# A change to a kernel

A Trainium2 kernel in raw Bass. Each change is traced through the code before it is run; then its result is given, and at the end why.

## The inputs

From the reference program:

~~~python
kernel_name = 'mk_decoder_postln_d1_seqx_r4_299f48'
~~~

The reference program's inputs, by name, type and shape:

~~~text
x: float32 [8, 512, 256]
ctx_1024: float32 [8, 64, 256]
L0_attn_ln_g: float32 [256]
L0_attn_ln_b: float32 [256]
L0_attn_W_in: float32 [1024, 256]
L0_attn_conv_w: float32 [512, 4]
L0_attn_conv_b: float32 [512]
L0_attn_W_x: float32 [48, 512]
L0_attn_W_dt: float32 [512, 16]
L0_attn_dt_bias: float32 [512]
L0_attn_A_log: float32 [512, 16]
L0_attn_D: float32 [512]
L0_attn_W_out: float32 [256, 512]
L0_xattn_Wq: float32 [256, 256]
L0_xattn_Wk: float32 [256, 256]
L0_xattn_Wv: float32 [256, 256]
L0_xattn_gru_wih: float32 [768, 256]
L0_xattn_gru_whh: float32 [768, 256]
L0_xattn_gru_bih: float32 [768]
L0_xattn_gru_bhh: float32 [768]
L0_xattn_slot_norm_w: float32 [256]
L0_xattn_input_norm_w: float32 [256]
L0_ffn_W_fc: float32 [1024, 256]
L0_ffn_W_proj: float32 [256, 1024]
~~~

## The kernel

This version passes the check below. Parts that the changes do not touch are left out, as marked.

~~~python
from contextlib import ExitStack
import numpy as np
import concourse.bass as bass
from concourse import mybir
F32 = mybir.dt.float32
BF16 = mybir.dt.bfloat16
ALU = mybir.AluOpType
ACT = mybir.ActivationFunctionType
AX = mybir.AxisListType
P = 128
BATCH, L, E = 8, 512, 256
DIN, NS, DTR, KC = 512, 16, 16, 4
M = 64
F = 4 * E
NI = 3
ET, DT, FT, TT = E // P, DIN // P, F // P, L // P
BC = 2 * NS
PAIRS = NS // 2
GROUPS = DT * PAIRS
LAG = 2
# ... lines 21 to 27 stand in the diff
    one, beta = np.float32(THRESHOLD), np.float32(BETA)
    def spikes(y):
        mem, n = np.float32(0.0), 0
        for _ in range(STEPS):
            mem = beta * mem + y - one * np.float32(mem > one)
            n += int(mem > one)
        return n
    points = []
    for n in range(STEPS):
        low, high = (int(np.float32(y).view(np.uint32)) for y in (0.0, 4.0))
        while high - low > 1:
            mid = (low + high) // 2
            low, high = (mid, high) if spikes(np.uint32(mid).view(np.float32)) <= n else (low, mid)
# ... lines 41 to 45 left out
for _name, _n in (("conv_w", DT * KC), ("conv_b", DT), ("dt_bias", DT), ("A_log", DT * NS), ("D", DT),
# ... lines 47 to 49 left out
NCOLS = _at
COUNTS = """
next_stat next_aggr next_ve next_rs next_norm next_full xnT_ready u_full pre_full upad_zero uacc_ready conv_step uth_ready u_ready
z_full zth_ready sz_ready sp_abs sp_exp sp_ln dt_ready dtu_ready da_zero yt_ready yback_full
bc_kept bc_out cb_in0 cb_in1 cb_in2 cb_in3 cb_in4 cb_in5 cb_in6 cb_in7 b_in0 b_in1 b_in2 da_ready mul_done scan_done hc_done hsum_done ypost_done yz_done
op_half op_full res_done post_stat post_aggr post_ve post_rs post_norm post_full hT_loaded
# ... lines 56 to 62 stand in the diff
    with ExitStack() as ctx:
        def sb(name, shape, dt=F32):
            return ctx.enter_context(nc.sbuf_tensor(name, shape, dt))
        def ps(name, shape):
            return ctx.enter_context(nc.psum_tensor(name, shape, F32))
        w_in = sb("w_in", [P, ET, 2 * DIN])
        w_x = sb("w_x", [P, DT, P])
        w_dt = sb("w_dt", [P, P])
        w_out = sb("w_out", [P, DT, E])
        whh = sb("whh", [P, ET, 3 * E])
        wvih = sb("wvih", [P, ET, 3 * E])
        mqk = sb("mqk", [P, ET, E])
        w_fc = sb("w_fc", [P, ET, F])
        w_pr = sb("w_pr", [P, FT, E])
        cols = sb("cols", [P, NCOLS])
        neg_a = sb("neg_a", [P, DT * NS])
        half_b = sb("half_b", [P, 6])
        half_d = sb("half_d", [P, DT])
        g_scale = sb("g_scale", [P, ET])
        ident = sb("ident", [P, P])
# ... lines 83 to 95 stand in the diff
        yv = reg_y
        xin = sb("xin", [P, TT, E])
        u2 = sb("u2", [P, DT, L])
        sz = sb("sz", [P, DT, L])
# ... lines 100 to 106 stand in the diff
        x2 = sb("x2", [P, TT, E])
        x2_old = sb("x2_old", [P, TT, E])
        x2T = sb("x2T", [P, ET, L])
        xs = sb("xs", [P, 4, 2 * L])
        tr, tz, zh, nn = (xs[:, j, :] for j in range(4))
        one_z = dtu[:, 0:2, :].rearrange("p c t -> p (c t)")
        y_sb = sb("y_sb", [P, 2 * L])[:]
        reg_m = sb("reg_m", [P, 4 * L])
        mem, acc = reg_m[:, 0:2 * L], reg_m[:, 2 * L:4 * L]
        hid = reg_m[:].rearrange("p (f t) -> p f t", t=L)
        xres = tr.rearrange("p (i e) -> p i e", e=E)
        cnt = sb("cnt", [P, 2 * L], BF16)[:]
        sc = sb("sc", [M, L])
        ex = sb("ex", [2 * M, L])
        sums = sb("sums", [2 * M, 2])
        rc = sb("rc", [P, TT])
        rt = sb("rt", [M, L])
        gT = sb("gT", [P, ET, M])
        pnT = sb("pnT", [P, ET, M])
        vw = sb("vw", [2 * M, 3 * P])
        ctxt = sb("ctxt", [M, E])
# ... lines 128 to 133 stand in the diff
        px = ps("px", [P, 2, L])
        g_banks = (px[:, 0, :], px[:, 1, :], pb[:, 3, :])
# ... lines 136 to 141 stand in the diff
        late_weights_in = ctx.enter_context(nc.semaphore("late_weights_in"))
        weights_in = ctx.enter_context(nc.semaphore("weights_in"))
        consts_done = ctx.enter_context(nc.semaphore("consts_done"))
        params_done = ctx.enter_context(nc.semaphore("params_done"))
        setup_full = ctx.enter_context(nc.semaphore("setup_full"))
        setup_copied = ctx.enter_context(nc.semaphore("setup_copied"))
        a_done = ctx.enter_context(nc.semaphore("a_done"))
        arrived = ctx.enter_context(nc.semaphore("arrived"))
        resumed = ctx.enter_context(nc.semaphore("resumed"))
        go = ctx.enter_context(nc.semaphore("go"))
        def col(name, j):
            return cols[:, COLS[name].start + j:COLS[name].start + j + 1]
# ... lines 154 to 156 left out
        wih = xs[:, 2:4, :].rearrange("p a t -> p (a t)")[:, 0:ET * 3 * E].rearrange("p (k n) -> p k n", k=ET)
        def pair(half, q):
            return bc_dram[half, 2 * q:2 * q + 2, :].rearrange("n t -> (n t)").partition_broadcast(P)
        def k_rows(w):
            return w.rearrange("(k p) n -> p k n", p=P)
        loads = [(cols, cols_d), (w_in, k_rows(w_inT)), (w_x, k_rows(w_xT)), (w_dt, w_dtT)]
# ... lines 163 to 169 stand in the diff
            eng.wait_ge(go, nxt)
            eng.sem_inc(resumed, 1)
        def iterations(eng, body):
            for i in range(3):
                body(i, True, i >= 1, i >= 2, False)
            with eng.Fori(3, BATCH) as i:
                body(i, True, True, True, True)
            for i in range(BATCH, BATCH + 3):
                body(i, False, i == BATCH, i <= BATCH + 1, True)
        SLOTS = GROUPS + LAG + 1
        SPIKE_AT = spike_points()
        SPIKE_OPS = STEPS + 1
        UPS = FT // 2
        def chunk_end(g):
# ... lines 184 to 234 stand in the diff
                        slot_step(*step, back=chunks_back(position) if mamba else 0, spikes=spikes, mamba=mamba)
                    else:
                        slot_step(*step, spikes=spikes, ffn=ffn, mamba=mamba)
        @block.sync
        def _(sp_):
            sp_.dma_start(xin[:], tokens(x, 0)).then_inc(first_x_in, 16)
# ... lines 241 to 250 left out
            def store_out(i):
                sp_.wait_ge(s["out_norm"], TT)
                sp_.dma_start(tokens(out, i - 3), acc.rearrange("p (i e) -> p i e", e=E)).then_inc(s["out_store"], 16)
            def body(i, mamba, slots, ffn, spikes):
                waits = []
                if mamba:
# ... lines 257 to 261 left out
                    sp_.wait_ge(s["bc_kept"], 1)
                    for half in range(2):
                        sp_.dma_start(bc_dram[half], xp[Q * half + DTR:Q * (half + 1), :]).then_inc(s["bc_out"], 16)
# ... lines 265 to 278 left out
                if mamba:
                    if slots:
                        sp_.wait_ge(s["h_done"], NI)
                    else:
                        sp_.wait_ge(s["scan_done"], GROUPS)
# ... lines 284 to 293 left out
        def _(pool):
# ... lines 295 to 301 left out
            def rstd(name):
                pool.wait_ge(s[f"{name}_ve"], 1)
                pool.tensor_tensor(stats[name][3][:], stats[name][2][:], mhalf[:], ALU.pow).then_inc(s[f"{name}_rs"], 1)
# ... lines 305 to 307 left out
            def slot_step(step, k=0, j=0, back=0, ffn=False, spikes=False, mamba=False):
# ... lines 309 to 311 left out
                elif step == "keep":
                    pool.wait_ge(s["z_ready"], 2 * k + 1)
                    pool.tensor_tensor(zh, tz, hT[:].rearrange("p a t -> p (a t)"), ALU.mult).then_inc(s["zh_done"], 1)
                elif step == "cand":
                    pool.wait_ge(s["n_ready"], ET * (k + 1))
                    pool.wait_ge(s["z_ready"], 2 * k + 2)
                    pool.tensor_tensor(nn, nn, one_z, ALU.mult).then_inc(s["nz_done"], 1)
# ... lines 319 to 321 left out
                elif (step, k) == ("final", 1):
                    rstd("x2")
                elif step == "out_stats":
                    rstd("out")
                elif step == "next_stats":
                    rstd("next")
                elif step == "dt":
                    step_size(k)
            def step_size(c):
                pool.wait_ge(s["sp_ln"], c + 1)
# ... lines 332 to 338 stand in the diff
                    pool.wait_ge(s["conv_step"], (KC - 1) * DT)
                    pool.memset(d_a[:, :, :, 0:1], 0.0).then_inc(s["da_zero"], 1)
                    step_size(0)
                filler("dt")
                for g in range(SLOTS):
                    if mamba and g < GROUPS:
                        q = g % PAIRS
                        pool.wait_ge(s["scan_done"], g + 1)
                        pool.wait_ge(s[f"cb_in{q}"], 16)
                        pool.tensor_tensor(h[:, g % HR], h[:, g % HR], cb[:, 2 * q:2 * q + 2], ALU.mult).then_inc(s["hc_done"], 1)
                    if mamba and chunk_end(g) is not None:
                        c = chunk_end(g)
                        pool.wait_ge(s["ypost_done"], c + 1)
                        pool.tensor_tensor(yv[:, c], yv[:, c], sz[:, c], ALU.mult).then_inc(s["yz_done"], 1)
                    filler(g)
                if mamba:
                    pool.wait_ge(s["scan_done"], GROUPS)
# ... lines 356 to 360 left out
        def _(pe):
# ... lines 362 to 374 left out
            def next_transposes():
                pe.wait_ge(s["next_norm"], TT)
# ... lines 377 to 392 left out
            def slot_step(step, k=0, j=0, back=0, ffn=False, spikes=False, mamba=False):
# ... lines 394 to 436 left out
                elif step == "gate_h":
                    if j == 1 and k == 0 and mamba:
                        pe.wait_ge(s["sp_abs"], DT)
# ... lines 440 to 445 left out
                elif step == "gate_x":
                    if j == 0:
                        pe.wait_ge(s["an_done"], k + 1)
                    rows = slice((j % 2) * M, (j % 2 + 1) * M)
                    pe.matmul(gate_bank[j], vw[rows, (j // 2) * P:(j // 2 + 1) * P], ex[rows], start=False, stop=True).then_inc(s["x_full"], 1)
# ... lines 451 to 455 left out
                elif step == "cand_x":
                    if j == 0:
                        pe.wait_ge(s["v1_done"], ET * (k + 1))
                    rows = slice(j * M, (j + 1) * M)
                    pe.matmul(cand_bank[j], vw[rows, 2 * P:3 * P], ex[rows], start=False, stop=True, skip_group_check=True).then_inc(s["x_full"], 1)
# ... lines 461 to 464 left out
                elif step == "final":
                    if k == 0:
                        pe.wait_ge(s["h_done"], NI)
                        for i2 in range(TT):
                            for e in range(ET):
                                o = (i2 % 2) * E + e * P
                                mm = pe.transpose(px[:, i2 // 2, o:o + P], hT[:, e, i2 * P:(i2 + 1) * P], ident[:])
                        mm.then_inc(s["x_full"], 1)
                    if k == 2:
                        pe.wait_ge(s["x2_norm"], TT)
                        for e in range(ET):
                            for i2 in range(TT):
                                mm = pe.transpose(px[:, e, i2 * P:(i2 + 1) * P], x2[:, i2, e * P:(e + 1) * P], ident[:])
                            mm.then_inc(s["x_full"], 1)
            def x_proj():
                pe.wait_ge(s["u_ready"], DT)
                for c in range(DT):
                    mm = pe.matmul(pb[:, 2, :], w_x[:, c], u2[:, c], start=(c == 0), stop=(c == DT - 1))
                mm.then_inc(s["pre_full"], 1)
            def dt_proj():
# ... lines 485 to 491 stand in the diff
                mm.then_inc(s["z_full"], 1)
            def out_proj(c):
                for i2 in range(TT):
                    mm = pe.matmul(pb[:, i2, 0:E], yv[:, c, i2 * P:(i2 + 1) * P], w_out[:, c], start=(c == 0), stop=(c == DT - 1))
                    if c == DT - 1:
# ... lines 497 to 499 left out
            def unit_start(half, name, j, back, mamba):
                reads = reads_before(half, name, j) if mamba else reads_before(half, name, j) - 1
                if reads > 0:
                    pe.wait_ge(s["unit_read"], reads)
                if back:
                    pe.wait_ge(s["ypost_done"], back)
            def ffn_up(half, j, back, mamba):
                unit_start(half, "up", j, back, mamba)
                f = half * UPS + j
                for e in range(ET):
                    mm = pe.matmul(unit_bank(half, "up", j, mamba), w_fc[:, e, f * P:(f + 1) * P], x2T[:, e], start=(e == 0), stop=(e == ET - 1))
                mm.then_inc(s["f_full"], 1)
            def ffn_down(half, i2, back, mamba):
                unit_start(half, "down", i2, back, mamba)
                pe.wait_ge(s["f_sq"], UPS * (half + 1))
                bank = unit_bank(half, "down", i2, mamba)
                for j in range(UPS):
                    mm = pe.matmul(bank[:, (i2 % 2) * E:(i2 % 2 + 1) * E], hid[:, j, i2 * P:(i2 + 1) * P], w_pr[:, half * UPS + j],
                                   start=(j == 0), stop=(j == UPS - 1))
                mm.then_inc(s["fd_full"], 1)
# ... lines 520 to 527 stand in the diff
                        mm = pe.matmul(py[:, cols_], h[:, g % HR, j, cols_], ident[:], is_transpose=True,
                                       start=(q == 0 and j == 0 and i2 == 0), stop=(q == PAIRS - 1 and j == 1), skip_group_check=True)
                mm.then_inc(s["hsum_done"], 1)
            def y_back(c, reads):
                if reads:
                    pe.wait_ge(s["unit_read"], reads)
                pe.wait_ge(s["yt_ready"], c + 1)
                for i2 in range(TT):
                    mm = pe.transpose(pc[:, i2 * P:(i2 + 1) * P], yv[:, c, i2 * P:(i2 + 1) * P], ident[:])
# ... lines 537 to 543 stand in the diff
                        z_proj(c)
                filler("z")
                filler("u")
                if mamba:
                    x_proj()
                filler("x")
                if mamba:
                    pe.wait_ge(s["sz_ready"], DT)
                    dt_proj()
                filler("dt")
                for g in range(SLOTS):
                    if mamba:
                        if chunk_end(g) is not None:
                            y_back(chunk_end(g), reads_before_slot(g) if ffn else 0)
                        if LAG <= g < GROUPS + LAG:
                            hsum(g - LAG)
                        if g == MERGE_SLOT and not slots:
                            merge_weights()
                    filler(g)
                if mamba:
                    pe.wait_ge(s["scan_done"], GROUPS)
                    pe.wait_ge(s["yz_done"], DT - 1)
# ... lines 566 to 568 left out
                if mamba:
                    pe.wait_ge(s["yz_done"], DT)
                    out_proj(DT - 1)
                if mamba:
                    next_transposes()
                    pe.wait_ge(s["res_done"], TT)
                    u_proj(0)
                    u_proj(1)
                    pe.wait_ge(s["post_norm"], TT)
# ... lines 578 to 588 left out
        def _(act):
            def merge_weights():
                act.wait_ge(setup_full, 1)
                act.activation(mqk[:], px[:, :, 0:E], ACT.Copy).then_inc(setup_copied, 1)
                for e1 in range(ET):
                    act.wait_ge(setup_full, 2 + e1)
                    act.activation(wvih[:, e1, :].rearrange("p (j n) -> p j n", n=384), px[:, :, 0:384], ACT.Copy).then_inc(setup_copied, 1)
            act.wait_ge(weights_in, 16 * len(loads))
            act.activation(neg_a[:], cols[:, COLS["A_log"]], ACT.Exp).then_inc(a_done, 1)
            def next_copies():
                for e in range(ET):
                    act.wait_ge(s["next_full"], e + 1)
                    act.activation(xnT[:, e], (pc, py)[e][:], ACT.Identity, scale=col("ln_g", e), bias=col("ln_b", e)).then_inc(s["xnT_ready"], 1)
            def u_copies(j):
                act.wait_ge(s["u_full"], j + 1)
                act.activation(upad[:, j, KC - 1:], pb[:, j, :], ACT.Copy)
                act.activation(u2[:, j], pb[:, j, :], ACT.Identity, scale=col("conv_w", j * KC + KC - 1),
                               bias=col("conv_b", j)).then_inc(s["uacc_ready"], 1)
            next_copies()
            act.wait_ge(s["upad_zero"], 1)
# ... lines 609 to 615 stand in the diff
                    if k == 1:
                        act.wait_ge(s["x_full"], 1)
                        for e in range(ET):
                            act.activation(pnT[:, e], px[:, 0, e * M:(e + 1) * M], ACT.Copy, scale=col("input_w", e)).then_inc(s["pnT_ready"], 1)
                    if k == 2:
                        act.wait_ge(s["x_full"], 2)
                        for e in range(ET):
                            act.activation(gT[:, e], px[:, 1, e * M:(e + 1) * M], ACT.Copy, scale=g_scale[:, e:e + 1]).then_inc(s["g_ready"], 1)
                    if k == 3:
                        for j in range(2):
                            act.wait_ge(s["x_full"], 3 + j)
                            act.activation(vw[j * M:(j + 1) * M], px[0:M, j, 0:384], ACT.Copy).then_inc(s["vw_ready"], 1)
                    return
                f0 = 4 + XR * k
                if step == "sq":
# ... lines 631 to 633 left out
                elif step == "norm":
# ... lines 635 to 637 left out
                    act.activation(rt[:], px[M:2 * M, 0, :], ACT.Ln, scale=1.0 / E, bias=rms_eps[M:2 * M, :]).then_inc(s["lnss_done"], 1)
                    act.wait_ge(s["lnss_done"], k + 1)
                    act.activation(rt[:], rt[:], ACT.Exp, scale=-0.5).then_inc(s["rsb_done"], 1)
                elif step == "score":
                    act.wait_ge(s["sc_done"], k + 1)
                    for half in (slice(0, M), slice(M, 2 * M)):
                        act.activation(ex[half], sc[:], ACT.Exp, bias=small[:, 4:5], accum_out=sums[half, 0:1]).then_inc(s["ex_done"], 1)
                elif step == "gate_x":
                    act.wait_ge(s["x_full"], f0 + 4 + j)
                    act.activation(xs[:, j // 2, (j % 2) * L:(j % 2 + 1) * L], gate_bank[j], ACT.Tanh, scale=0.5,
                                   bias=half_b[:, j:j + 1]).then_inc(s["trz_ready"], 1)
                elif step == "reset":
                    act.wait_ge(s["trz_ready"], 4 * k + 2)
                    act.activation(tr, tr, ACT.Copy, scale=0.5, bias=0.5).then_inc(s["r_ready"], 1)
                elif step == "keep":
                    act.wait_ge(s["trz_ready"], 4 * k + 4)
                    act.activation(one_z, tz, ACT.Copy, scale=-0.5, bias=0.5)
                    act.activation(tz, tz, ACT.Copy, scale=0.5, bias=0.5).then_inc(s["z_ready"], 2)
                elif step == "up":
                    if spikes and k == 0 and j == 0:
                        act.wait_ge(s["out_norm"], TT)
                    if spikes and k == 0 and j == 2:
                        act.wait_ge(s["out_store"], 16)
                    act.wait_ge(s["f_full"], UPS * k + j + 1)
                    act.activation(hid[:, j], unit_bank(k, step, j, mamba), ACT.Relu).then_inc(s["unit_read"], 1)
                    act.wait_ge(s["unit_read"], reads_before(k, "up", j) + 1)
                    act.activation(hid[:, j], hid[:, j], ACT.Square).then_inc(s["f_sq"], 1)
                elif step == "down" and k == 0 and j % 2:
                    act.wait_ge(s["fd_full"], j + 1)
                    act.activation(y_sb[:, (j // 2) * L:(j // 2 + 1) * L], unit_bank(k, step, j, mamba), ACT.Copy).then_inc(s["unit_read"], 1)
                elif step == "keep_x2":
# ... lines 669 to 675 stand in the diff
                    for c in range(1, DT):
                        act.activation(sp[:, c], sp[:, c], ACT.Ln, bias=1.0).then_inc(s["sp_ln"], 1)
                elif step == "cand":
                    for j in range(ET):
                        act.wait_ge(s["x_full"], f0 + 10 + j)
                        act.activation(nn[:, j * L:(j + 1) * L], cand_bank[j], ACT.Tanh,
                                       bias=col("bih", 4 + j)).then_inc(s["n_ready"], 1)
                elif step == "final" and k == 3:
                    for e in range(ET):
                        act.wait_ge(s["x_full"], 4 + XR * NI + 2 + e)
# ... lines 686 to 692 stand in the diff
                    act.activation(dtu[:, j], u2[:, j], ACT.Tanh, scale=0.5).then_inc(s["uth_ready"], 1)
# ... lines 694 to 703 stand in the diff
                    z_tanh(2)
                    u_tanh(0)
                    u_tanh(1)
                    z_tanh(3)
                filler("z")
                if mamba:
                    u_tanh(2)
                    u_tanh(3)
                filler("u")
                if mamba or slots:
# ... lines 714 to 720 stand in the diff
                    act.wait_ge(s["sp_abs"], 1)
# ... lines 722 to 729 stand in the diff
                    if g == 0:
# ... lines 731 to 740 stand in the diff
                        if g == 0:
                            decay(0)
                        if g + 1 < GROUPS:
                            decay(g + 1)
                        if g > LAG and (g - LAG) % PAIRS == PAIRS - 1:
                            c = (g - LAG) // PAIRS
                            act.wait_ge(s["hsum_done"], PAIRS * (c + 1))
                            act.wait_ge(s["dt_ready"], DT)
                            act.activation(yv[:, c], py[:], ACT.Copy).then_inc(s["yt_ready"], 1)
                        if g == MERGE_SLOT and not slots:
                            merge_weights()
                    filler(g)
                filler("end")
                if mamba:
                    next_copies()
                    act.wait_ge(s["upad_zero"], 1)
                    u_copies(0)
                    u_copies(1)
                    if slots:
                        act.wait_ge(s["x_full"], 4 + XR * NI + 1)
                    for e in range(ET):
                        act.wait_ge(s["post_full"], e + 1)
                        act.activation(hT[:, e], px[:, e, :], ACT.Copy).then_inc(s["hT_loaded"], 1)
# ... lines 764 to 768 left out
        def _(dve):
            def norm_stats(name, src):
                st, mv, var, _ = stats[name]
                for i2 in range(TT):
                    dve.bn_stats(st[:, i2], src[:, i2]).then_inc(s[f"{name}_stat"], 1)
                dve.wait_ge(s[f"{name}_stat"], TT)
                for i2 in range(TT):
                    dve.bn_aggr(mv[:, i2], st[:, i2]).then_inc(s[f"{name}_aggr"], 1)
                dve.wait_ge(s[f"{name}_aggr"], TT)
                dve.tensor_scalar(var[:], mv[:, :, 1], LN_EPS, None, ALU.add).then_inc(s[f"{name}_ve"], 1)
            def norm_apply(name, src, dst):
                _, mv, _, rstd = stats[name]
                dve.wait_ge(s[f"{name}_rs"], 1)
                for i2 in range(TT):
                    dve.tensor_scalar(dst[:, i2], src[:, i2], mv[:, i2, 0:1], rstd[:, i2:i2 + 1], ALU.subtract,
                                      ALU.mult).then_inc(s[f"{name}_norm"], 1)
            dve.wait_ge(first_x_in, 16)
            norm_stats("next", xin)
            norm_apply("next", xin, xn)
# ... lines 788 to 790 left out
            dve.tensor_scalar(neg_a[:], neg_a[:], -1.0, None, ALU.mult)
            dve.tensor_tensor(half_b[:], cols[:, COLS["bih"]], cols[:, COLS["bhh"]], ALU.add).then_inc(params_done, 1)
            dve.wait_ge(params_done, 1)
            dve.tensor_scalar(half_b[:], half_b[:], 0.5, None, ALU.mult)
            dve.tensor_scalar(half_d[:], cols[:, COLS["D"]], 0.5, None, ALU.mult)
            dve.tensor_scalar(g_scale[:], cols[:, COLS["slot_w"]], SCALE, None, ALU.mult)
            dve.tensor_scalar(w_x[:], w_x[:], 0.5, None, ALU.mult).then_inc(params_done, 1)
            dve.wait_ge(params_done, 2)
            dve.tensor_scalar(w_x[:, :, DTR:Q], w_x[:, :, DTR:Q], 0.5, None, ALU.mult)
            meet(dve, 1)
            def slot_step(step, k=0, j=0, back=0, ffn=False, spikes=False, mamba=False):
                if step == "spike":
                    spike(k)
# ... lines 804 to 811 stand in the diff
                elif step == "down" and k == 1 and j % 2:
                    half = y_sb[:, (j // 2) * L:(j // 2 + 1) * L]
                    dve.wait_ge(s["unit_read"], reads_before(k, step, j))
                    dve.wait_ge(s["fd_full"], TT + j + 1)
                    dve.tensor_tensor(half, half, unit_bank(k, step, j, mamba), ALU.add).then_inc(s["unit_read"], 1)
                elif step == "next_stats":
                    dve.wait_ge(s["xin_load"], 16)
                    norm_stats("next", xin)
                if step == "ctx":
                    if k == 0:
                        dve.wait_ge(s["c_sq"], 1)
                        dve.tensor_scalar(small[:, 1:2], small[:, 0:1], 1.0 / E, RMS_EPS, ALU.mult, ALU.add).then_inc(s["c_ve"], 1)
                    return
                f0 = 4 + XR * k
                if step == "score":
                    dve.wait_ge(s["rsb_done"], k + 1)
                    dve.tensor_tensor_reduce(out=sc[:], in0=px[0:M, 0, :], in1=rt[:], scale=1.0, scalar=-3.0e38, op0=ALU.mult, op1=ALU.max,
                                             accum_out=small[:, 3:4]).then_inc(s["mx_done"], 1)
                    dve.wait_ge(s["mx_done"], k + 1)
                    dve.tensor_scalar(small[:, 4:5], small[:, 3:4], -1.0, None, ALU.mult).then_inc(s["sc_done"], 1)
# ... lines 832 to 834 left out
                elif step == "recol":
                    dve.wait_ge(s["x_full"], f0 + 2)
                    dve.tensor_scalar(rc[:], px[:, 0, 0:TT], RMS_EPS, None, ALU.add).then_inc(s["cs_eps"], 1)
                    dve.wait_ge(s["cs_eps"], k + 1)
                    dve.reciprocal(rc[:], rc[:]).then_inc(s["rc_done"], 1)
                elif step == "renorm":
                    dve.wait_ge(s["x_full"], f0 + 3)
                    dve.scalar_tensor_tensor(ex[:], ex[:], sums[:, 1:2], px[:, 0, :], ALU.mult, ALU.mult).then_inc(s["an_done"], 1)
                elif step == "hold":
                    dve.wait_ge(s["r_ready"], k + 1)
                    for j2 in range(ET):
                        dve.wait_ge(s["x_full"], f0 + 8 + j2)
                        dve.scalar_tensor_tensor(cand_bank[j2], cand_bank[j2], col("bhh", 4 + j2), tr[:, j2 * L:(j2 + 1) * L], ALU.add,
                                                 ALU.mult).then_inc(s["v1_done"], 1)
                elif step == "final":
                    x2v = x2[:].rearrange("p i e -> p (i e)")
                    if k == 0:
                        if ffn:
                            dve.wait_ge(s["x2_kept"], 1)
# ... lines 854 to 858 left out
                    if k == 1:
                        norm_apply("x2", x2, x2)
            def spike(n):
                if n:
                    dve.wait_ge(s["spike"], n)
                if n == 0:
                    ins = dve.tensor_scalar(cnt, y_sb, SPIKE_AT[0], None, ALU.is_gt)
                elif n < STEPS:
                    ins = dve.scalar_tensor_tensor(cnt, y_sb, SPIKE_AT[n], cnt, ALU.is_gt, ALU.add)
                else:
                    dve.scalar_tensor_tensor(mem, cnt, 1.0 / STEPS, x2_old[:].rearrange("p i e -> p (i e)"), ALU.mult,
                                             ALU.add).then_inc(s["out_res"], 1)
# ... lines 871 to 880 stand in the diff
                filler("start")
                if mamba:
                    for c0 in (0, 2):
                        for t in range(KC - 1):
                            for c in (c0, c0 + 1):
                                if t:
                                    dve.wait_ge(s["conv_step"], 3 * c0 + 2 * t + c - c0 - 1)
                                dve.scalar_tensor_tensor(u2[:, c], upad[:, c, t:t + L], col("conv_w", c * KC + t), u2[:, c],
                                                         ALU.mult, ALU.add).then_inc(s["conv_step"], 1)
                filler("z")
                if mamba:
                    for c in range(DT):
                        dve.wait_ge(s["uth_ready"], c + 1)
                        dve.scalar_tensor_tensor(u2[:, c], dtu[:, c], 1.0, u2[:, c], ALU.add, ALU.mult).then_inc(s["u_ready"], 1)
                    for c in range(DT):
                        gate(c)
                filler("x")
                filler("dt")
                def step_input(c):
                    dve.wait_ge(s["dt_ready"], c + 1)
                    dve.tensor_tensor(pb[:, 0, :], dt[:, c], u2[:, c], ALU.mult).then_inc(s["dtu_ready"], 1)
                def mul(g):
                    c = g // PAIRS
                    dve.wait_ge(s[f"b_in{g % HB}"], 16 * (g // HB + 1))
                    if g % PAIRS == 0:
# ... lines 906 to 913 stand in the diff
                    dve.wait_ge(s["da_ready"], g + 1)
# ... lines 915 to 921 stand in the diff
                        if g == 0:
                            step_input(0)
# ... lines 924 to 929 stand in the diff
                            mul(g + 1)
                        if chunk_end(g) is not None:
                            c = chunk_end(g)
                            dve.wait_ge(s["yback_full"], c + 1)
                            dve.scalar_tensor_tensor(yv[:, c], u2[:, c], half_d[:, c:c + 1], pc[:], ALU.mult, ALU.add).then_inc(s["ypost_done"], 1)
                        if g == MERGE_SLOT and not slots:
                            dve.wait_ge(late_weights_in, 16 * len(late_loads))
                            dve.tensor_scalar(w_out[:], w_out[:], 0.5, None, ALU.mult)
                    filler(g)
                filler("end")
                if mamba:
                    dve.wait_ge(s["op_half"], 1)
                    norm_apply("next", xin, xn)
                    dve.wait_ge(s["xres_load"], 16)
                    for i2 in range(TT):
                        dve.wait_ge(s["op_full"], i2 + 1)
                        dve.scalar_tensor_tensor(xres[:, i2], xres[:, i2], 2.0, pb[:, i2, 0:E], ALU.mult, ALU.add).then_inc(s["res_done"], 1)
                    dve.wait_ge(s["res_done"], TT)
# ... lines 948 to 953 left out
def kernel(**inputs):
# ... lines 955 to 957 left out
    def rows(a, n):
# ... lines 959 to 985 left out
~~~

## The check

Each version is built for the chip and then run in the instruction-level simulator with its race detector on. The run must end, and the outputs must be finite and agree with the reference within bounds. A version can fail by a data race, a semaphore race, a deadlock, NaN or inf, wrong values, a read of memory that it has not written, or a refusal by the build. The simulator fills memory that was never written with NaN and refuses most reads of bytes that still belong to an earlier tile. The race detector takes semaphore waits and drains, with what follows from them, as order. Queue order serves between TensorE's matmuls and transposes, except in the row-tile case below; on another engine it does not order a compute instruction's write after an earlier compute instruction's read, whatever the distance. It also counts as data races, when nothing orders them, two engines on one PSUM bank and 32-partition quadrant, reads included; two matmuls from different row tiles of one tiling mode into one bank and quadrant; and two Pool instructions in which different Q7 cores both read or both write the same 16 partitions, the cores being counted from each operand's start partition. A wait on an engine's compute instruction covers its earlier compute instructions. Most reads of SBUF or PSUM bytes last written under another tensor's name are refused, padding included.

## Change 1, to the kernel above

~~~diff
--- before.py
+++ after.py
@@ -21,7 +21,8 @@
 SCALE = float(E) ** -0.5
 LN_EPS, RMS_EPS = 1e-5, 1e-6
 BETA, THRESHOLD, STEPS = 0.9, 1.0, 5
-HR = 3
+HR = 4
+DR = 3
 HB = 3
 Q = 32
 def spike_points():
@@ -56,7 +57,7 @@
 c_sq c_ve c_rs c_norm x_full pnT_ready g_ready vw_ready sq_ready lnss_done rsb_done mx_done sc_done ex_done
 rz_done cs_eps rc_done an_done trz_ready r_ready z_ready zh_done v1_done n_ready nz_done h_done
 xs_done x2_stat x2_aggr x2_ve x2_rs x2_norm x2T_ready
-f_full unit_read f_sq fd_full spike x2_kept out_res out_stat out_aggr out_ve out_rs out_norm
+f_full unit_read f_sq fd_full spike x2_kept out_res out_stat out_aggr out_ve out_rs out_shift out_norm
 xin_load xres_load ctx_load out_store
 """.split()
 def decoder_layer(nc, bc_dram, x, ctx_in, cols_d, w_inT, w_xT, w_dtT, w_outT, wq_d, wk_d, wv_d, wihT, whhT, w_fcT, w_prT, out):
@@ -83,13 +84,14 @@
         ones = sb("ones", [P, M])
         mhalf = sb("mhalf", [P, TT])
         rms_eps = sb("rms_eps", [P, 1])
-        reg_a = sb("reg_a", [P, 2060 + HR * 1024])
+        reg_a = sb("reg_a", [P, (DR + HR) * 1024])
         reg_y = sb("reg_y", [P, DT, L])
         upad = reg_a[:, 0:2060].rearrange("p (c t) -> p c t", c=DT)
-        d_a = reg_a[:, 0:2048].rearrange("p (s n t) -> p s n t", s=2, n=2)
-        h = reg_a[:, 2060:].rearrange("p (s n t) -> p s n t", s=HR, n=2)
-        h2 = reg_a[:, 2060:].rearrange("p (s t) -> p s t", s=HR)
-        d_a2 = reg_a[:, 0:2048].rearrange("p (s t) -> p s t", s=2)
+        d_a = reg_a[:, 0:DR * 1024].rearrange("p (s n t) -> p s n t", s=DR, n=2)
+        h = reg_a[:, DR * 1024:].rearrange("p (s n t) -> p s n t", s=HR, n=2)
+        h2 = reg_a[:, DR * 1024:].rearrange("p (s t) -> p s t", s=HR)
+        d_a2 = reg_a[:, 0:DR * 1024].rearrange("p (s t) -> p s t", s=DR)
+        xp = h2[:, HR - 1, 0:L]
         xn = reg_y[:, 0:2, :].rearrange("p a (b e) -> p (a b) e", e=E)
         xnT = reg_y[:, 2:4, :]
         sp = reg_y
@@ -100,7 +102,6 @@
         dt = sb("dt", [P, DT, L])
         dtu = sb("dtu", [P, DT, L])
         cb = sb("cb", [P, NS, L])
-        xp = sb("xp", [P, L])
         bb = sb("bb", [P, HB, 2, L])
         x1 = sb("x1", [P, TT, E])
         hT = sb("hT", [P, ET, L])
@@ -128,6 +129,7 @@
         small = sb("small", [M, 8])
         stats = {n: (sb(f"{n}_st", [P, TT, 6]), sb(f"{n}_mv", [P, TT, 2]), sb(f"{n}_var", [P, TT]),
                      sb(f"{n}_rstd", [P, TT])) for n in ("next", "post", "x2", "out")}
+        shift = sb("shift", [P, TT])
         pb = ps("pb", [P, 4, L])
         py = ps("py", [P, L])
         pc = ps("pc", [P, L])
@@ -136,6 +138,7 @@
         gate_bank = (g_banks[1], g_banks[2], g_banks[0], g_banks[1])
         cand_bank = (g_banks[2], g_banks[0])
         XR = 11
+        dt_banks = (pb[:, 0, :], pc[:], py[:], pb[:, 3, :])
         z_banks = (pc[:], py[:], pb[:, 0, :], pb[:, 1, :])
         s = {n: ctx.enter_context(nc.semaphore(n)) for n in COUNTS}
         first_x_in = ctx.enter_context(nc.semaphore("first_x_in"))
@@ -163,7 +166,9 @@
         late_loads = [(w_out, k_rows(w_outT)), (wq, k_rows(wq_d)), (wk, k_rows(wk_d)), (wv, k_rows(wv_d)),
                       (wih, k_rows(wihT)), (whh, k_rows(whhT)), (w_fc, k_rows(w_fcT)), (w_pr, k_rows(w_prT))]
         MERGE_SLOT = 10
-        STORE_AT = 11
+        STORE_AT = 7
+        ROUNDS_AT = (2, 11, 20)
+        UNITS_AT = (4, 9, 10, 11, 13, 18, 19, 20, 22, 26, 27, 28, 29, 30, 31, 32)
         block = ctx.enter_context(nc.Block())
         def meet(eng, nxt):
             eng.drain().then_inc(arrived, 1)
@@ -184,51 +189,64 @@
             c, r = divmod(g - LAG, PAIRS)
             return c - 1 if 1 <= c <= DT and r == 0 else None
         plan = {}
-        def place(position, *steps):
-            plan.setdefault(position, []).extend(steps)
-        def place_round(k, positions):
-            parts = ([("sq", k)], [("norm", k)], [("score", k)], [("gate_h", k, 0), ("gate_h", k, 1)], [("soft", k)], [("colsum", k)],
-                     [("recol", k)], [("spread", k)], [("renorm", k)], [("gate_x", k, 0), ("gate_x", k, 1), ("reset", k)],
-                     [("gate_h", k, 2), ("gate_h", k, 3)], [("gate_x", k, 2), ("gate_x", k, 3), ("keep", k), ("cand_h", k, 0)],
-                     [("cand_h", k, 1)], [("hold", k)], [("cand_x", k, 0), ("cand_x", k, 1)], [("cand", k)])
-            for position, part in zip(positions, parts):
-                place(position, *part)
+        ENGINES = ("pe", "act", "dve", "pool")
+        def place(position, *steps, on=ENGINES):
+            for engine in on:
+                plan.setdefault((engine, position), []).extend(steps)
+        def place_round(k, b):
+            for position, *steps in ((b + 1, ("norm", k), ("gate_h", k, 0)), (b + 3, ("colsum", k), ("gate_h", k, 1), ("spread", k)),
+                                     (b + 4, ("gate_x", k, 0), ("gate_x", k, 1), ("gate_h", k, 2)),
+                                     (b + 5, ("gate_h", k, 3), ("gate_x", k, 2), ("gate_x", k, 3), ("cand_h", k, 0)), (b + 6, ("cand_h", k, 1)),
+                                     (b + 7, ("cand_x", k, 0), ("cand_x", k, 1))):
+                place(position, *steps, on=("pe",))
+            for position, *steps in ((b, ("sq", k)), (b + 1, ("norm", k)), (b + 2, ("score", k)), (b + 4, ("gate_x", k, 0), ("gate_x", k, 1), ("reset", k)),
+                                     (b + 5, ("gate_x", k, 2), ("gate_x", k, 3)), (b + 6, ("keep", k)), (b + 7, ("cand", k))):
+                place(position, *steps, on=("act",))
+            for position, step in ((b + 1, ("score", k)), (("mid", b + 2), ("soft", k)), (b + 2, ("recol", k)), (("mid", b + 3), ("renorm", k)),
+                                   (("mid", b + 6), ("hold", k))):
+                place(position, step, on=("dve",))
+            for position, step in ((b + 5, ("keep", k)), (b + 6, ("cand", k))):
+                place(position, step, on=("pool",))
         place("start", ("ctx", 0), ("ctx_norm",))
-        place("z", ("ctx", 1), ("ctx", 2))
-        place("u", ("ctx", 3))
+        place(0, ("ctx", 1))
+        place(1, ("ctx", 2))
+        place(2, ("ctx", 3))
         for position, n in zip(("x", "x", "dt", "dt", "dt", "dt"), range(SPIKE_OPS)):
             place(position, ("spike", n))
         units = [(half, *unit) for half in range(2) for unit in [("up", f) for f in range(UPS)] + [("down", i2) for i2 in range(TT)]]
-        for position, (half, name, j) in zip((10, 11, 12, 13, 19, 19, 19, 20, 21, 23, 24, 25, 29, 30, 31, 31), units):
-            place(position, (name, half, j))
-        place_round(0, ('u', 'x', 'dt', 0, 0, 0, 1, 1, 2, 2, 3, 4, 5, 6, 6, 7))
-        place_round(1, (9, 9, 10, 10, 11, 11, 12, 12, 13, 13, 14, 15, 16, 17, 17, 18))
-        place_round(2, (20, 20, 21, 21, 22, 22, 23, 23, 24, 24, 25, 26, 27, 28, 28, 29))
+        place(0, ("rest",), on=("act",))
+        place(0, ("out_stats",))
+        place(2, ("out_shift",), on=("dve",))
+        place(3, ("out_norm",), on=("act",))
         place(1, ("sp_exp",))
         place(2, ("sp_ln",))
-        for position, c in zip((3, 6, 6), range(1, DT)):
-            place(position, ("dt", c))
-        place(4, ("out_stats",))
-        place(8, ("out_norm",))
-        place(26, ("keep_x2",))
-        place(27, ("next_stats",))
-        place(31, ("final", 0))
-        place(33, ("final", 1))
-        place("end", ("final", 2), ("final", 3))
-        SPIKE_STEPS = ("spike", "out_stats", "out_norm")
+        place(25, ("keep_x2",))
+        for position, (half, name, j) in zip(UNITS_AT, units):
+            place(position, (name, half, j))
+        for n, b in enumerate(ROUNDS_AT):
+            place_round(n, b)
+        for position, c in zip((3, 4, 8), range(1, DT)):
+            place(position, ("dt", c), on=("pool",))
+        place(15, ("next_stats",))
+        place(30, ("final", 0))
+        place(32, ("final", 1), on=("dve",))
+        place(31, ("final", 1), on=("pool",))
+        place(33, ("final", 2), on=("pe",))
+        place(34, ("final", 3), on=("act",))
+        SPIKE_STEPS = ("spike", "out_stats", "out_shift", "out_norm")
         FFN_STEPS = ("up", "down", "keep_x2")
-        MAMBA_STEPS = ("next_stats", "sp_exp", "sp_ln", "dt")
+        MAMBA_STEPS = ("next_stats", "sp_exp", "sp_ln", "dt", "rest")
         def reads_before(half, name, j):
             return half * (UPS + TT // 2) + (j if name == "up" else UPS + j // 2)
         def unit_bank(half, name, j, mamba):
             return py[:] if not mamba and reads_before(half, name, j) % 2 else pc[:]
         def reads_before_slot(g):
             return sum(step[0] == "up" or (step[0] == "down" and step[2] % 2 == 1)
-                       for position in range(g) for step in plan.get(position, ()))
+                       for position in range(g) for step in plan.get(("pe", position), ()))
         def chunks_back(g):
             return sum(chunk_end(position) is not None for position in range(g + 1))
-        def take(position, slot_step, mamba, slots, ffn, spikes):
-            for step in plan.get(position, ()):
+        def take(engine, position, slot_step, mamba, slots, ffn, spikes):
+            for step in plan.get((engine, position), ()):
                 kind = step[0]
                 if (spikes if kind in SPIKE_STEPS else ffn if kind in FFN_STEPS else mamba if kind in MAMBA_STEPS else slots):
                     if kind in ("up", "down"):
@@ -332,7 +350,7 @@
                 pool.tensor_tensor(dt[:, c], dt[:, c], sp[:, c], ALU.add).then_inc(s["dt_ready"], 1)
             def body(i, mamba, slots, ffn, spikes):
                 def filler(position):
-                    take(position, slot_step, mamba, slots, ffn, spikes)
+                    take("pool", position, slot_step, mamba, slots, ffn, spikes)
                 for position in ("start", "z", "u", "x"):
                     filler(position)
                 if mamba:
@@ -485,7 +503,7 @@
                 pe.wait_ge(s["bc_kept"], 1)
                 for c in range(DT):
                     rows = slice(Q * c, Q * c + DTR)
-                    pe.matmul(pb[:, c, :], w_dt[rows, :], xp[rows, :], start=True, stop=True).then_inc(s["pre_full"], 1)
+                    pe.matmul(dt_banks[c], w_dt[rows, :], xp[rows, :], start=True, stop=True).then_inc(s["pre_full"], 1)
             def z_proj(c):
                 for e in range(ET):
                     mm = pe.matmul(z_banks[c], w_in[:, e, (DT + c) * P:(DT + c + 1) * P], xnT[:, e], start=(e == 0), stop=(e == ET - 1))
@@ -520,8 +538,11 @@
             def hsum(g):
                 c, q = g // PAIRS, g % PAIRS
                 pe.wait_ge(s["hc_done"], g + 1)
-                if q == 0 and c:
-                    pe.wait_ge(s["yt_ready"], c)
+                if q == 0:
+                    if c:
+                        pe.wait_ge(s["yt_ready"], c)
+                    else:
+                        pe.wait_ge(s["sp_abs"], 3)
                 for j in range(2):
                     for i2 in range(TT):
                         cols_ = slice(i2 * P, (i2 + 1) * P)
@@ -537,7 +558,7 @@
                 mm.then_inc(s["yback_full"], 1)
             def body(i, mamba, slots, ffn, spikes):
                 def filler(position):
-                    take(position, slot_step, mamba, slots, ffn, spikes)
+                    take("pe", position, slot_step, mamba, slots, ffn, spikes)
                 filler("start")
                 if mamba:
                     for c in range(DT):
@@ -609,7 +630,15 @@
             for j in range(DT):
                 u_copies(j)
             meet(act, 1)
+            def softplus_parts(c):
+                act.wait_ge(s["pre_full"], 2 + c)
+                act.activation(dt[:, c], dt_banks[c], ACT.Relu, bias=col("dt_bias", c))
+                act.activation(sp[:, c], dt_banks[c], ACT.Abs, bias=col("dt_bias", c)).then_inc(s["sp_abs"], 1)
             def slot_step(step, k=0, j=0, back=0, ffn=False, spikes=False, mamba=False):
+                if step == "rest":
+                    softplus_parts(2)
+                    softplus_parts(3)
+                    return
                 if step == "ctx":
                     if k == 0:
                         act.activation(sc[:, 0:E], ctxt[:], ACT.Square, accum_out=small[:, 0:1]).then_inc(s["c_sq"], 1)
@@ -669,7 +698,13 @@
                     if spikes:
                         act.wait_ge(s["out_res"], 1)
                     act.activation(x2_old[:], x2[:], ACT.Copy).then_inc(s["x2_kept"], 1)
+                elif step == "out_norm":
+                    act.wait_ge(s["out_shift"], 1)
+                    for i2 in range(TT):
+                        act.activation(acc.rearrange("p (i e) -> p i e", e=E)[:, i2], mem.rearrange("p (i e) -> p i e", e=E)[:, i2], ACT.Identity,
+                                       scale=stats["out"][3][:, i2:i2 + 1], bias=shift[:, i2:i2 + 1]).then_inc(s["out_norm"], 1)
                 elif step == "sp_exp":
+                    act.wait_ge(s["sp_abs"], DT)
                     act.activation(sp[:, 1:], sp[:, 1:], ACT.Exp, scale=-1.0).then_inc(s["sp_exp"], 1)
                 elif step == "sp_ln":
                     act.wait_ge(s["sp_exp"], 2)
@@ -686,7 +721,7 @@
                         act.activation(x2T[:, e], px[:, e, :], ACT.Copy).then_inc(s["x2T_ready"], 1)
             def body(i, mamba, slots, ffn, spikes):
                 def filler(position):
-                    take(position, slot_step, mamba, slots, ffn, spikes)
+                    take("act", position, slot_step, mamba, slots, ffn, spikes)
                 filler("start")
                 def u_tanh(j):
                     act.wait_ge(s["conv_step"], 6 * (j // 2) + 5 + j % 2)
@@ -694,10 +729,6 @@
                 def z_tanh(j):
                     act.wait_ge(s["z_full"], j + 1)
                     act.activation(sz[:, j], z_banks[j], ACT.Tanh, scale=0.5).then_inc(s["zth_ready"], 1)
-                def softplus_parts(c):
-                    act.wait_ge(s["pre_full"], 2 + c)
-                    act.activation(dt[:, c], pb[:, c, :], ACT.Relu, bias=col("dt_bias", c))
-                    act.activation(sp[:, c], pb[:, c, :], ACT.Abs, bias=col("dt_bias", c)).then_inc(s["sp_abs"], 1)
                 if mamba:
                     z_tanh(0)
                     z_tanh(1)
@@ -714,7 +745,7 @@
                     act.preload_act_table_set(LN_EXP)
                 if mamba:
                     act.wait_ge(s["pre_full"], 1)
-                    act.activation(xp[:], pb[:, 2, :], ACT.Copy).then_inc(s["bc_kept"], 1)
+                    act.activation(xp, pb[:, 2, :], ACT.Copy).then_inc(s["bc_kept"], 1)
                 filler("x")
                 if mamba:
                     softplus_parts(0)
@@ -722,8 +753,7 @@
                     act.activation(sp[:, 0], sp[:, 0], ACT.Exp, scale=-1.0).then_inc(s["sp_exp"], 1)
                     act.wait_ge(s["sp_exp"], 1)
                     act.activation(sp[:, 0], sp[:, 0], ACT.Ln, bias=1.0).then_inc(s["sp_ln"], 1)
-                    for c in range(1, DT):
-                        softplus_parts(c)
+                    softplus_parts(1)
                 filler("dt")
                 def decay(g):
                     c, n = g // PAIRS, 2 * (g % PAIRS)
@@ -731,10 +761,10 @@
                         act.wait_ge(s["da_zero"], 1)
                     if g % PAIRS == 0:
                         act.wait_ge(s["dt_ready"], c + 1)
-                    if g >= 2:
-                        act.wait_ge(s["scan_done"], g - 1)
+                    if g >= DR:
+                        act.wait_ge(s["scan_done"], g - DR + 1)
                     for j in range(2):
-                        ins = act.activation(d_a[:, g % 2, j, 1:], dt[:, c, 1:], ACT.Exp, scale=neg_a[:, c * NS + n + j:c * NS + n + j + 1])
+                        ins = act.activation(d_a[:, g % DR, j, 1:], dt[:, c, 1:], ACT.Exp, scale=neg_a[:, c * NS + n + j:c * NS + n + j + 1])
                     ins.then_inc(s["da_ready"], 1)
                 for g in range(SLOTS):
                     if mamba:
@@ -804,8 +834,9 @@
                 elif step == "out_stats":
                     dve.wait_ge(s["out_res"], 1)
                     norm_stats("out", memv)
-                elif step == "out_norm":
-                    norm_apply("out", memv, accv)
+                elif step == "out_shift":
+                    dve.wait_ge(s["out_rs"], 1)
+                    dve.scalar_tensor_tensor(shift[:], stats["out"][1][:, :, 0], -1.0, stats["out"][3][:], ALU.mult, ALU.mult).then_inc(s["out_shift"], 1)
                 elif step == "ctx_norm":
                     dve.wait_ge(s["c_rs"], 1)
                     dve.tensor_scalar(ctxt[:], ctxt[:], small[:, 2:3], None, ALU.mult).then_inc(s["c_norm"], 1)
@@ -871,10 +902,9 @@
                     return
                 ins.then_inc(s["spike"], 1)
             memv = mem.rearrange("p (i e) -> p i e", e=E)
-            accv = acc.rearrange("p (i e) -> p i e", e=E)
             def body(i, mamba, slots, ffn, spikes):
                 def filler(position):
-                    take(position, slot_step, mamba, slots, ffn, spikes)
+                    take("dve", position, slot_step, mamba, slots, ffn, spikes)
                 def gate(c):
                     dve.wait_ge(s["zth_ready"], c + 1)
                     dve.scalar_tensor_tensor(sz[:, c], sz[:, c], 1.0, z_banks[c], ALU.add, ALU.mult).then_inc(s["sz_ready"], 1)
@@ -906,8 +936,6 @@
                         dve.wait_ge(s["dtu_ready"], c + 1)
                     if g:
                         dve.wait_ge(s["scan_done"], g)
-                    else:
-                        dve.wait_ge(s["sp_abs"], 3)
                     dve.tensor_tensor(pb[:, 1:3, :], bb[:, g % HB], pb[:, 0:1, :].to_broadcast([P, 2, L]),
                                       ALU.mult).then_inc(s["mul_done"], 1)
                 def scan(g):
@@ -915,7 +943,7 @@
                     dve.wait_ge(s["mul_done"], g + 1)
                     if g >= HR:
                         dve.wait_ge(s["hsum_done"], g - HR + 1)
-                    dve.tensor_tensor_scan(h2[:, g % HR], d_a2[:, g % 2], pb[:, 1:3, :].rearrange("p a t -> p (a t)"), 0.0,
+                    dve.tensor_tensor_scan(h2[:, g % HR], d_a2[:, g % DR], pb[:, 1:3, :].rearrange("p a t -> p (a t)"), 0.0,
                                            ALU.mult, ALU.add).then_inc(s["scan_done"], 1)
                 for g in range(SLOTS):
                     if mamba:
@@ -924,6 +952,8 @@
                             mul(0)
                         if g < GROUPS:
                             scan(g)
+                    filler(("mid", g))
+                    if mamba:
                         if g < GROUPS - PAIRS and g % PAIRS == PAIRS - 1:
                             step_input(g // PAIRS + 1)
                         if g + 1 < GROUPS:
~~~

### Trace

1. Hunks in order.
- HR 3→4; new DR = 3.
- New count `out_shift`.
- reg_a grows to 7168 words: d_a has 3 slots in 0:3072, h has 4 from 3072, xp becomes `h2[:, HR - 1, 0:L]`. The xp tensor is dropped.
- New `shift` [P,4].
- `dt_banks` = pb0, pc, py, pb3.
- STORE_AT 7, ROUNDS_AT, UNITS_AT.
- `plan` is keyed by engine; rounds, units and finals get new positions.
- dt_proj writes dt_banks; hsum(0) waits sp_abs 3.
- softplus_parts 2 and 3 become the step "rest".
- out_norm moves to ScalarE, with out_shift on VectorE.
- decay and scan index d_a modulo DR.
- mul(0) loses its sp_abs wait; "mid" fillers are added.

2. Space. In KiB per partition: weights 44.5, reg_a 28, reg_y 8, xin 4, u2, sz, dt and dtu 32, cb 32, bb 12, x1, hT, x2, x2_old and x2T 20, xs 16, y_sb 4, reg_m 8, cnt 2, sc, ex and rt 6, gT and pnT 1, vw 1.5, ctxt 1: 220 KiB = 225,280 bytes. Small items (cols near 480, ident 512, neg_a 256, ones 256, stats 640, the rest about 150) add about 2,300. The sum is near 227,600 of 229,376 (224 KiB). The old sum, about 216 KiB, already exceeded 208 and built, so the full 16 KiB scratch is not deducted here. It fits.

3. xp inside h slot 3: can scan(3) overwrite it before its readers finish? The matmul readers are dt_proj c=0..3. On ScalarE, filler(0) runs "rest", whose softplus_parts(3) waits pre_full 5; decay(3) follows at g=2, and scan(3) waits `da_ready` 4. The DMA readers raise bc_out. The loads of bb are in left-out lines, but mul waits b_in, and that data comes from bc_dram. For the next iteration, the last slot-3 reader is hsum(31), and ScalarE waits hsum_done 32 at g=33. No fault appears in the printed lines.

4. d_a slots. decay(3) reuses slot 0 after scan_done 1; decay(31) uses slot 1, last read by scan(28), and waits 29. That is `g - DR + 1`. The memset `d_a[:, :, :, 0:1]` covers all three slots and follows conv_step 12, hence all upad reads. scan(4) waits hsum_done 1. The indices agree.

5. dt_banks. pc, py and pb0 were z banks; dt_proj follows sz_ready 4, and gate follows zth_ready. Each of the four row tiles has its own bank. pb3 is gate_bank[1]: `gate_h` j=1 k=0 waits sp_abs DT. py is next written by hsum(0), after sp_abs 3. pc is next written by ffn_up(0,0) at position 4, with no wait of its own (reads 0, back 0), but hsum(0) at slot 2 has already made the PE queue wait sp_abs 3, which covers softplus_parts(1). Closed.

6. The removed sp_abs wait in mul(0). It guarded pb1 and pb2, which no longer hold dt results. The remaining reader of pb2, the xp copy, precedes sp_ln 1 → dt_ready 1 → step_input(0). That chain orders it.

7. out_norm. shift = -mean·rstd, and Identity with scale rstd and bias shift equals the old formula. ScalarE waits out_shift, which follows out_rs. up j=0 at position 4 waits out_norm 4 before writing hid over mem; j=2 waits out_store. Per-partition scale and bias are legal on ScalarE.

8. Deadlock in round 0 (b=2)? VectorE recol at slot 4 waits for colsum in PE slot 5, which needs hc_done 4 and so scan 4, already issued. hold at mid 8 needs cand_h 1 in PE slot 8, whose hsum(6) needs scan 7. Pool cand at slot 8 waits for ScalarE cand at 9, which needs cand_x in PE slot 9; hsum(7) there needs hc_done 8 from Pool slot 7. In round 1, Pool cand at 17 waits for ScalarE slot 18, where down 1 waits fd_full 2; PE needs ypost_done 2 from VectorE slot 18, which needs nothing from Pool past slot 16. No cycle shows.

9. Units against y_back, which share pc in a mamba iteration (`unit_bank` returns pc). UPS = 4 and TT = 4, so UNITS_AT gives half 0: up 4, 9, 10, 11; down 13, 18, 19, 20. Half 1: up 22, 26, 27, 28; down 29, 30, 31, 32. chunk_end is non-None at g = 10, 18, 26, 34.

10. Does a pair of downs straddle a chunk end? down 0 at slot 13 writes `bank[:, 0:256]`. Nobody reads it there: ScalarE's branch is `k == 0 and j % 2`, so both halves are read together after down 1 with fd_full 2. down 1 is at slot 18.

11. PE at slot 18 first runs `y_back(chunk_end(g), ...)`, then hsum(16), then filler(18). y_back(1) writes `pc[:, i2 * P:(i2 + 1) * P]` for i2 = 0..3, all 512 columns, including 0:256. Its wait is reads_before_slot(18) = 4, the four ups; down 0 is not counted because 0 is even. Nothing holds the transpose back, and it replaces down 0's result.

12. Then down 1 waits ypost_done 2 and writes columns 256:512. ScalarE copies pc[:, 0:512] into `y_sb[:, 0:L]`. Columns 0:256 now hold transposed yv of chunk 1, not tokens 0..127 of the feed-forward half. All writes are TensorE in queue order, VectorE's read precedes down 1 through ypost_done, and ScalarE's read follows fd_full. So there is neither a race nor a semaphore fault; the data are simply replaced by finite numbers.

13. The old positions put half 0's downs at 19, 19, 19, 20, with no chunk end inside a pair. In the new list, pair 19/20 and half 1's pairs 29/30 and 31/32 are clean. Only 13/18 straddles.

14. Reach: iterations with mamba and ffn are i = 2..7, so six batches get wrong y_sb for 128 tokens. Half 1 adds to it, the spike thresholds count it, and cnt/STEPS enters the output. If both values always crossed the same thresholds, the output would stay unchanged; that is unlikely.

15. Weighing: the overwrite in step 11 is certain on every schedule. Left-out waits in gate_h and cand_h remain unseen, but nothing printed shows a race. The forecast is a run that ends with finite but wrong values.

Verdict before the run: it gives wrong values (chance of passing: 6 in 100).

### Result

The version deadlocked.

~~~text
DeadlockException: Deadlock detected!
simulate(): machine quiescent with 26 timeline(s) still parked — deadlock:
  core 0 I-1678: parked on SemWait { wait: SyncWait { sync_type: semaphore, id: 123, ant_name: Some("yt_ready"), wait_mode: sem_ge_imm, wait_value: Some(1), wait_reg: None }, receive_overhead_ns: 29 }
  core 0 I-198: parked on SemWait { wait: SyncWait { sync_type: semaphore, id: 139, ant_name: Some("mul_done"), wait_mode: sem_ge_imm, wait_value: Some(13), wait_reg: None }, receive_overhead_ns: 0 }
  core 0 I-3952: parked on SemWait { wait: SyncWait { sync_type: semaphore, id: 120, ant_name: Some("dt_ready"), wait_mode: sem_ge_imm, wait_value: Some(4), wait_reg: None }, receive_overhead_ns: 8 }
[cut]
~~~

## Trying a fix

ScalarE waits `dt_ready` 4 at slot 9, before `filler(9)`, as reg_y holds both yv and sp. Pool's slot 8 takes `("cand", 0)` before `("dt", 3)`; cand needs `n_ready` from ScalarE's `filler(9)`. The new 8 in `zip((3, 4, 8), ...)` closes that cycle. TensorE parks on `yt_ready` 1; `mul_done` 13 is likely a sync load. The message is cut. Slot 6 frees dt(3) without dropping the wait.
A second cycle: TensorE's slot 26 takes up 1 of half 1 first, waiting `ypost_done` 3; VectorE posts it after mid 26's hold, which needs `("cand_h", 2, 1)` behind that up. Slot 25 avoids it. Pair 13/18 (steps 10 to 12) straddles y_back(1); both downs at 13 keep it whole.

~~~diff
--- before.py
+++ after.py
@@ -169,5 +169,5 @@
         STORE_AT = 7
         ROUNDS_AT = (2, 11, 20)
-        UNITS_AT = (4, 9, 10, 11, 13, 18, 19, 20, 22, 26, 27, 28, 29, 30, 31, 32)
+        UNITS_AT = (4, 9, 10, 11, 13, 13, 19, 20, 22, 25, 27, 28, 29, 30, 31, 32)
         block = ctx.enter_context(nc.Block())
         def meet(eng, nxt):
@@ -226,5 +226,5 @@
         for n, b in enumerate(ROUNDS_AT):
             place_round(n, b)
-        for position, c in zip((3, 4, 8), range(1, DT)):
+        for position, c in zip((3, 4, 6), range(1, DT)):
             place(position, ("dt", c), on=("pool",))
         place(15, ("next_stats",))
~~~

dt(3) at Pool slot 6 needs only `sp_ln` 4 from ScalarE slot 2. The up at 25 waits `ypost_done` 2, and y_back(2) then waits `unit_read` 8, given by ScalarE slot 25. Both downs at 13 need `ypost_done` 1 and `f_sq` 4; y_back(1) then waits 5 reads. No space is added. The remaining risk is in left-out lines: the sync engine's xin load against `("next_stats",)` at 15, and waits inside the round steps. Chance of passing: 66 in 100.

The patched version passed the check.

The run confirms that the three moves together build, end and agree with the reference; the patched version was not run on a chip. No run tested a move alone, so the second cycle and the straddled pair rest on recounting. The patch cures the fault and keeps every `wait_ge` line, though some counts follow the new positions; it gives up only three of the change's positions. Lowering ScalarE's wait before the `yv` copy to `c + 1` would also open the first cycle. The sync-load reading rested on left-out lines.

## Why change 1 failed

The rule comes from the code: each engine runs its list in order, and a `wait_ge` holds everything behind it, so a producer must not stand behind a wait that needs its own consumer.

Before the change, dt 3 stood at position 6 and round 0's cand at 7, both ahead of ScalarE's wait. In round 2, cand_h 1 and hold stood at 27 and 28, and no unit stood at 26.

A chip would hang too: the Trainium skill's hang guide names unsatisfiable semaphore waits.

The trace in hindsight. Step 8 went wrong. It followed "Pool cand at slot 8 waits for ScalarE cand at 9, which needs cand_x in PE slot 9" and closed with "No cycle shows". It assumed that ScalarE reaches its cand freely. It did not list what ScalarE runs earlier in slot 9, nor what Pool runs after cand in slot 8. Step 1 gave the dt moves no mention of their own, and no step visited them. Step 8 also took hold only in round 0, where no chunk ends in its slot; in round 2 it meets the chunk end at 26.

Steps 9 to 13 hold by recount: the straddled pair is a separate fault of values. It and the second cycle need `ffn`, so they arise in iteration 2 at the earliest, and the deadlock of iteration 1 comes first. Step 15 ranked the overwrite first and forecast a run that ends, a forecast that rested on step 8 and fell with it. The patched version moves down 1 to 13, beside down 0, so no chunk ends between them.

To carry over. When per-engine step positions change, list for each moved step what its engine runs just before it in that slot, including waits in the main loop ahead of the filler, and follow each wait to its producer's place in its own queue.
